# A change to a kernel

A Trainium2 kernel in Tile. Each change is traced through the code before it is run; then its result is given, and at the end why.

## The inputs

From the reference program:

~~~python
kernel_name = 'mk_xattn_ffn_d2_seqx_r4_82c9ed'
~~~

The reference program's inputs, by name, type and shape:

~~~text
x: float32 [16, 128, 512]
ctx_2048: float32 [16, 128, 512]
pos_BxS2: int32 [16, 128]
itok_BxS_4096_4607: int32 [16, 128]
L0_xattn_ln_w: float32 [512]
L0_xattn_ln_b: float32 [512]
L0_xattn_wq: float32 [2048, 512]
L0_xattn_wq_scale: float32 []
L0_xattn_q_in_scale: float32 [512]
L0_xattn_wqx: float32 [2048, 512]
L0_xattn_wqx_scale: float32 []
L0_xattn_qx_in_scale: float32 [512]
L0_xattn_wk: float32 [1024, 512]
L0_xattn_wk_scale: float32 []
L0_xattn_k_in_scale: float32 [512]
L0_xattn_wv: float32 [1024, 512]
L0_xattn_wv_scale: float32 []
L0_xattn_v_in_scale: float32 [512]
L0_xattn_w_kv_x: float32 [2048, 512]
L0_xattn_qln_w: float32 [128]
L0_xattn_qln_b: float32 [128]
L0_xattn_kln_w: float32 [128]
L0_xattn_kln_b: float32 [128]
L0_xattn_qxln_w: float32 [128]
L0_xattn_qxln_b: float32 [128]
L0_xattn_kxln_w: float32 [128]
L0_xattn_kxln_b: float32 [128]
L0_xattn_wproj: float32 [512, 4096]
L0_xattn_proj_w_scale: float32 []
L0_xattn_proj_in_scale: float32 []
L0_xattn_proj_smooth: float32 [4096]
L0_ffn_Wg: float32 [512, 8]
L0_ffn_w1: float32 [8, 512, 2048]
L0_ffn_w2: float32 [8, 2048, 512]
L1_xattn_Wq: float32 [2048, 512]
L1_xattn_Wk: float32 [512, 512]
L1_xattn_Wv: float32 [512, 512]
L1_xattn_Wo: float32 [512, 2048]
L1_xattn_q_norm_w: float32 [128]
L1_xattn_k_norm_w: float32 [128]
L1_ffn_router_w: float32 [8, 512]
L1_ffn_w1: float32 [8, 704, 512]
L1_ffn_w2: float32 [8, 512, 352]
~~~

## The kernel

This version passes the check below. Parts that the changes do not touch are left out, as marked.

~~~python
from contextlib import ExitStack
import numpy as np
import concourse.bass as bass
import concourse.tile as tile
from concourse import mybir
from concourse.masks import make_identity
from concourse._compat import with_exitstack
F32 = mybir.dt.float32
BF16 = mybir.dt.bfloat16
I32 = mybir.dt.int32
U32 = mybir.dt.uint32
U16 = mybir.dt.uint16
F32R = mybir.dt.float32r
AF = mybir.ActivationFunctionType
ALU = mybir.AluOpType
AX = mybir.AxisListType
PSUM = bass.MemoryType.PSUM
DRAM = bass.MemoryType.DRAM
P = 128
NB = 16
D = 512
NC = D // P
NH = 16
G0 = 8
G1 = 4
E = 8
SPAN = NB * P
CAP = 640
NBLK0 = CAP // P
FF0 = 2048
FF1 = 352
W_UNITS = 28
RAW_BUFS = 3
NBLK1 = (2 * SPAN + E * (P - 1)) // P
FW1 = NC * 2 * FF1
FW = FW1 + 3 * D
FP8_MAX = 448.0
SCALE = float(np.float32(1.0 / np.sqrt(128.0)))
TWO_PI = float(2.0 * np.pi)
TWO_PI_A = 6.28125
TWO_PI_B = float(np.float32(TWO_PI - TWO_PI_A))
TWO_PI_C = float(TWO_PI - TWO_PI_A - TWO_PI_B)
ROUND = 12582912.0
V_LNW, V_LNB, V_INS, V_SMOOTH, V_QLN, V_SCALARS, V_END = 0, 4, 8, 24, 56, 64, 70
QLN_W, QLN_B, KLN_W, KLN_B, QXLN_W, QXLN_B, KXLN_W, KXLN_B = range(V_QLN, V_QLN + 8)
S_WQ, S_WK, S_WV, S_WQX, S_PROJ_W, S_PROJ_IN = range(V_SCALARS, V_SCALARS + 6)
class InOrder:
    def __init__(self, tc, engine):
        self.tc, self.engine = tc, engine
    def __getattr__(self, name):
        call = getattr(self.engine, name)
        def emit(*args, **kwargs):
            return self.tc.keep_in_program_order(call(*args, **kwargs))
        return emit
class Engines:
    def __init__(self, tc, nc):
        self.tensor, self.vector = InOrder(tc, nc.tensor), InOrder(tc, nc.vector)
        self.scalar, self.gpsimd = InOrder(tc, nc.scalar), InOrder(tc, nc.gpsimd)
        self.sync = nc.sync
class Ops:
# ... lines 61 to 66 left out
        self.before = self.t(const, [P, P], F32, "before")
# ... lines 68 to 88 left out
    def t(self, pool, shape, dt, tag, bufs=None):
        self.uid += 1
        return pool.tile(shape, dt, name=f"{tag}_{self.uid}", tag=tag, bufs=bufs)
    def rsqrt(self, out, in_):
        self.nc.gpsimd.tensor_tensor(out, in_, self.mhalf[:, : in_.shape[1]], ALU.pow)
    def ln_stats(self, pool, in_, eps):
        nc = self.nc
        st = self.t(pool, [P, 6], F32, "ln_st", 2)
        mv = self.t(pool, [P, 2], F32, "ln_mv", 2)
        nc.vector.bn_stats(st, in_)
        nc.vector.bn_aggr(mv, st)
        rs = self.t(pool, [P, 1], F32, "ln_rs", 2)
        nc.vector.tensor_scalar(rs, mv[:, 1:2], eps, None, ALU.add)
        return mv, rs
    def layernorm(self, pool, out, in_, eps):
        mv, rs = self.ln_stats(pool, in_, eps)
        self.rsqrt(rs, rs)
        self.nc.vector.tensor_scalar(out, in_, mv[:, 0:1], rs, ALU.subtract, ALU.mult)
    def transpose4(self, psum, in_, n=4):
        ps = self.t(psum, [P, n, P], F32, "tr")
        for c in range(n):
            self.nc.tensor.transpose(ps[:, c, :], in_[:, c * P : (c + 1) * P], self.ident)
        return ps
class Router:
    def __init__(self, ops, pool, x_dram, w, probs, hi_first, rows, turned):
        nc = ops.nc
        self.ops, self.pool, self.x_dram = ops, pool, x_dram
# ... lines 116 to 120 left out
        self.table = t(pool, [P, 2 * P], F32, "r_table")
        nc.gpsimd.memset(self.table, 0.0)
        self.weight = t(pool, [P, NB, 2], F32, "r_weight")
# ... lines 124 to 128 left out
class Routing:
    def __init__(self, router, j, x, work, psum):
        self.r, self.j, self.x, self.work, self.psum = router, j, x, work, psum
    def tile(self, shape, dt, tag, bufs):
        return self.r.ops.t(self.work, shape, dt, tag, bufs)
    def stats(self):
        self.mv, self.rs = self.r.ops.ln_stats(self.work, self.x, 1e-5)
    def power(self):
        self.r.ops.rsqrt(self.rs, self.rs)
    def normed(self):
        nc, j = self.r.ops.nc, self.j
        self.xn = self.tile([P, D], F32, *self.r.rows)
        nc.vector.tensor_scalar(
            self.xn, self.x, self.mv[:, 0:1], self.rs, ALU.subtract, ALU.mult
        )
        nc.sync.dma_start(out=self.r.x_dram[j * P : (j + 1) * P, :], in_=self.xn)
    def turn(self):
        self.ps = self.r.ops.transpose4(self.psum, self.xn)
    def turned(self):
        self.xT = self.tile([P, NC, P], F32, *self.r.turned)
        self.r.ops.nc.scalar.copy(self.xT, self.ps)
    def logits(self):
        r = self.r
        self.pl = r.ops.t(self.psum, [P, D], F32, "mm")
        for c in range(NC):
            r.ops.nc.tensor.matmul(
                self.pl[:, :E], self.xT[:, c, :], r.w[:, c, :], start=(c == 0), stop=(c == NC - 1)
            )
    def top(self):
        nc = self.r.ops.nc
        self.v = self.tile([P, E], F32, "r_v", 2)
        self.mx = self.tile([P, E], F32, "r_mx", 2)
        self.s1 = self.tile([P, 4], F32, "r_s1", 2)
        if self.r.probs:
            nc.vector.tensor_reduce(self.s1[:, 0:1], self.pl[:, :E], AX.X, ALU.max, negate=True)
        else:
            nc.vector.tensor_copy(self.v, self.pl[:, :E])
            nc.vector.max(self.mx, self.v)
            nc.vector.tensor_scalar(self.s1[:, 0:1], self.mx[:, 0:1], -1.0, None, ALU.mult)
    def exps(self):
        nc, s1 = self.r.ops.nc, self.s1
        if self.r.probs:
            nc.scalar.activation(
                self.v, self.pl[:, :E], AF.Exp, bias=s1[:, 0:1], scale=1.0, accum_out=s1[:, 1:2]
            )
        else:
            nc.scalar.activation(
                s1[:, 1:2], self.mx[:, 1:2], AF.Exp, bias=s1[:, 0:1], scale=1.0
            )
    def choice(self):
# ... lines 179 to 190 left out
        ix = self.tile([P, E], U32, "r_ix", 2)
# ... lines 192 to 199 left out
        self.mask = self.tile([P, E], F32, "r_mask", 2)
        nc.vector.tensor_tensor(self.mask, oh[:, 0, :], oh[:, 1, :], ALU.add)
    def ranks(self):
        ops = self.r.ops
        self.pp = ops.t(self.psum, [P, D], F32, "mm")
        ops.nc.tensor.matmul(self.pp[:, :E], ops.before, self.mask, start=True, stop=False)
        ops.nc.tensor.matmul(self.pp[:, :E], ops.ones, self.r.macc, start=False, stop=True)
    def slots(self):
# ... lines 208 to 211 left out
        slots = self.tile([P, E], F32, "r_slots", 2)
        nc.vector.tensor_tensor(slots, self.pp[:, :E], r.base, ALU.add)
        prod = self.tile([P, 2, E], F32, "r_prod", 2)
# ... lines 215 to 217 left out
        slot = self.tile([P, 2], F32, "r_slot", 2)
# ... lines 219 to 222 left out
        si = self.tile([P, 3, 2], I32, "r_si", 2)
# ... lines 224 to 226 left out
        self.lohi = self.tile([P, 2, 2], F32, "r_lohi", 2)
        nc.vector.tensor_copy(self.lohi, si[:, 1:3, :])
    def onehots(self):
        r, j = self.r, self.j
        nc, iota = r.ops.nc, r.ops.iota
        first, second = (1, 0) if r.hi_first else (0, 1)
        self.one = self.tile([P, 2, P], F32, "r_one", 1)
        self.two = self.tile([P, 2, 2 * P], F32, "r_two", 1)
# ... lines 235 to 242 left out
    def entry(self):
        r = self.r
        self.pt = r.ops.t(self.psum, [P, D], F32, "mm")
        for k in range(2):
            r.ops.nc.tensor.matmul(
                self.pt[:, : 2 * P], self.one[:, k, :], self.two[:, k, :],
                start=(k == 0), stop=(k == 1),
            )
    def entered(self):
        r = self.r
        r.ops.nc.vector.tensor_tensor(r.table, r.table, self.pt[:, : 2 * P], ALU.add)
def project(ops, psum, xT, w, cols):
    ps = ops.t(psum, [P, D], F32, "mm")
    for c in range(NC):
        ops.nc.tensor.matmul(
            ps, xT[:, c, :], w[:, c, cols], start=(c == 0), stop=(c == NC - 1)
        )
    return ps
QUARTERS = ((1, 0), (1, 1), (0, 0), (0, 1))
KINDS = ("q", "k", "v", "qx")
MADE = (("qx",), ("k", "v"), ("q",), ())
WEIGHTS = ("k", "q0", "v", "q1", "p0", "p1")
BANKS0 = {"mm": 3, "tr": 2, "sc": 1, "pv": 1, "po": 1}
ORDER = (
# ... lines 267 to 278 left out
STEP_NAMES = {
# ... lines 280 to 283 left out
def first_head(quarter):
    half, part = QUARTERS[quarter]
    return half * NH + part * 8
def flat(a):
    return a.rearrange("p c t -> p (c t)")
def heads(a):
    return a.rearrange("p (h d) -> p h d", d=P)
class Layer0:
    def __init__(self, ops, args, x_dram, vec, router, small, wpool, work, dram, banks):
        nc, t = ops.nc, ops.t
        self.ops, self.args, self.x_dram, self.vec, self.router = ops, args, x_dram, vec, router
        self.wpool, self.work, self.banks = wpool, work, banks
# ... lines 296 to 313 left out
        for i, (col, scale, by) in enumerate((
            (QLN_W, S_WQ, SCALE), (QLN_B, None, SCALE), (KLN_W, S_WK, 1.0), (KLN_B, None, 1.0),
            (QXLN_W, S_WQX, SCALE), (QXLN_B, None, SCALE), (KXLN_W, None, 1.0),
            (KXLN_B, None, 1.0),
        )):
# ... lines 319 to 327 left out
        self.at = [{} for _ in range(4 * NB)]
    def is_pair(self, quarter, what):
        return QUARTERS[quarter][0] == 0 or what not in ("k", "v")
    def pieces_of(self, quarter, what):
        n = NC if self.is_pair(quarter, what) else NC // 2
        return [(quarter, what, i) for i in range(n)]
    def source(self, quarter, what):
        half, part = QUARTERS[quarter]
# ... lines 336 to 348 left out
    def mean(self, w):
        nc = self.ops.nc
        m = self.ops.t(self.wpool, [P, 4], F32, "mean", 3)
        nc.vector.tensor_reduce(m, heads(w), AX.X, ALU.add)
        nc.vector.tensor_scalar(m, m, 1.0 / P, None, ALU.mult)
        return m
    def centre(self, w, m):
        self.ops.nc.gpsimd.tensor_tensor(
            heads(w), heads(w), m.unsqueeze(2).to_broadcast([P, 4, P]), ALU.subtract
        )
    def prepare(self, quarter, what, i):
        ops, nc, t = self.ops, self.ops.nc, self.ops.t
# ... lines 361 to 375 left out
        def cut():
            made["cut"] = t(self.wpool, [P, D], F32, "cut", 2)
            nc.vector.tensor_scalar(
                made["cut"].bitcast(U32), raw.bitcast(U32), 12, 12, ALU.logical_shift_right,
                ALU.logical_shift_left,
            )
        def halves():
            w = self.w[quarter, what, i] = t(self.wpool, [P, 2, D], F32R, "w", W_UNITS)
            nc.scalar.copy(w[:, 0, :], made["cut"])
            nc.gpsimd.tensor_tensor(w[:, 1, :], raw, made["cut"], ALU.subtract)
# ... lines 386 to 394 left out
    def weight_step(self):
        if self.pieces and len(self.begun) < RAW_BUFS and self.units:
            self.units -= 1
            piece = self.pieces.pop(0)
            self.begun.append((piece, self.prepare(*piece)))
        if self.begun:
            piece, calls = self.begun.pop(0)
            calls.pop(0)()
            if calls:
                self.begun.append((piece, calls))
            else:
                self.finished.add(piece)
    def weight(self, quarter, what):
        pieces = self.pieces_of(quarter, what)
        while not all(p in self.finished for p in pieces):
            assert self.begun or self.units
            self.weight_step()
        return [self.w[p] for p in pieces]
    def used(self, n, what):
        quarter, b = divmod(n, NB)
        if b == NB - 1:
            self.units += len(self.pieces_of(quarter, what))
    def project(self, n, xT, what):
        quarter = n // NB
        ops, nc = self.ops, self.ops.nc
        ps = ops.t(self.banks, [P, D], F32, "mm")
        pair = self.is_pair(quarter, what)
        ws = [(u, i) for u in self.weight(quarter, what) for i in range(2)]
        for at, (u, i) in enumerate(ws):
# ... lines 424 to 428 left out
        return ps
    def squares(self, ps):
        nc, t = self.ops.nc, self.ops.t
        sq = t(self.work, [P, P], F32, "hn_sq", 2)
        ss = t(self.work, [P, 4], F32, "hn_ss", 4)
        for h in range(4):
            nc.scalar.activation(
                sq, ps[:, h * P : (h + 1) * P], AF.Square, accum_out=ss[:, h : h + 1]
            )
        return ss
    def head_rsqrt(self, ss, ws2):
        rs = self.ops.t(self.work, [P, 4], F32, "hn_rs", 4)
        self.ops.nc.gpsimd.tensor_scalar(rs, ss, ws2, 1e-5, ALU.mult, ALU.add)
        self.ops.rsqrt(rs, rs)
        return rs
    def head_scale(self, ps, rs, tag):
        out = self.ops.t(self.work, [P, D], F32, tag, 1 if tag == "kn" else 2)
        self.ops.nc.vector.tensor_tensor(
            heads(out), heads(ps), rs.unsqueeze(2).to_broadcast([P, 4, P]), ALU.mult
        )
        return out
    def affine(self, pt, col, tag, bufs):
        out = self.ops.t(self.work, [P, 4, P], F32, tag, bufs)
        self.ops.nc.scalar.activation(
            out, pt, AF.Identity, bias=self.lw[:, col + 1 : col + 2],
            scale=self.lw[:, col : col + 1],
        )
        return out
    def grid(self, y):
        nc = self.ops.nc
        m = self.ops.t(self.work, [P, 4, P], BF16, "q_m", 2)
        nc.vector.tensor_scalar(m.bitcast(U16), y.bitcast(U16), 0x7FFF, None, ALU.bitwise_and)
        nc.vector.tensor_scalar(m, m, 1.5 * 2.0**-6, 2.0**20, ALU.max, ALU.mult)
        return m
    def on_grid(self, engine, y, m):
        c = self.ops.t(self.work, [P, 4, P], F32, "q_c", 2)
        engine.tensor_tensor(c, y, m, ALU.add)
        return c
    def load(self, n):
        ops, nc, t, work, s = self.ops, self.ops.nc, self.ops.t, self.work, self.at[n]
# ... lines 469 to 484 left out
    def load_v(self, n):
        ops, t, s = self.ops, self.ops.t, self.at[n]
        quarter, b = divmod(n, NB)
        if QUARTERS[quarter][0] == 1:
            s["xv"] = t(self.work, [P, NC, P], F32, "xv", 2)
            ops.nc.sync.dma_start(out=s["xv"], in_=self.args["ctxT"][b])
        else:
            s["xv"] = t(self.work, [P, NC, P], F32R, "xv", 2)
            self.fetch("v", b, s["xv"])
    def load_x(self, n):
        quarter, b = divmod(n, NB)
        x = self.at[n]["xr"] = self.ops.t(self.work, [P, D], F32, "xr", 3)
        old = self.args["x"][b * P : (b + 1) * P, :] if quarter == 0 else self.x_dram[b]
        self.ops.nc.sync.dma_start(out=x, in_=old)
    def fetch(self, kind, b, out):
        self.ops.nc.sync.dma_start(out=flat(out).bitcast(F32), in_=self.kept[kind][b])
    def step(self, name, n):
        ops, nc, t, work = self.ops, self.ops.nc, self.ops.t, self.work
        quarter, b = divmod(n, NB)
        half = QUARTERS[quarter][0]
# ... lines 505 to 551 left out
    def norm_step(self, name, b, s):
        ops, nc, t, vec, x = self.ops, self.ops.nc, self.ops.t, self.vec, s["x"]
# ... lines 554 to 562 left out
        else:
            lnT = s["lnT"] = t(self.work, [P, NC, P], F32, "lnT", 2)
            for c in range(NC):
                nc.scalar.activation(
                    lnT[:, c, :], s["x_tr"][:, c, :], AF.Identity,
                    bias=vec[:, V_LNB + c : V_LNB + c + 1],
                    scale=vec[:, V_LNW + c : V_LNW + c + 1],
                )
            nc.sync.dma_start(out=self.kept["lnT"][b], in_=flat(lnT))
    def made_step(self, what, kind, b, s):
        ops, nc, t, work = self.ops, self.ops.nc, self.ops.t, self.work
# ... lines 574 to 579 left out
        elif what == "clip":
            y = s["y", kind]
            nc.gpsimd.tensor_scalar(y, y, FP8_MAX, -FP8_MAX, ALU.min, ALU.max)
        elif what == "msk":
            s["m", kind] = self.grid(s["y", kind])
# ... lines 585 to 593 left out
    def chunk_step(self, name, c, n, s):
        ops, nc, t, work = self.ops, self.ops.nc, self.ops.t, self.work
        quarter = n // NB
        half = QUARTERS[quarter][0]
        if name == "Qp":
            s["q_ps", c] = self.project(n, s["xq"], f"q{c}")
        elif name == "sqQ":
            s["q_ss", c] = self.squares(s["q_ps", c])
        elif name == "rsQ":
            i = 0 if half == 0 else 3
            s["q_rs", c] = self.head_rsqrt(s["q_ss", c], self.ws2[:, i : i + 1])
        elif name == "qn":
# ... lines 606 to 608 left out
        elif name == "qT":
            s["qT", c] = self.affine(s["q_tr", c], 0 if half == 0 else 4, "qT", 1)
        elif name == "sc":
            sc = s["sc", c] = t(self.banks, [P, 4, P], F32, "sc")
            for h in range(4):
                nc.tensor.matmul(
                    sc[:, h, :], s["qT", c][:, h, :], s["kT"][:, 2 * c + h // 2, :],
                    start=True, stop=True,
                )
        elif name == "nm":
            nm = s["nm", c] = t(work, [P, 4], F32, "sm_nm", 2)
            nc.vector.tensor_reduce(nm, s["sc", c], AX.X, ALU.max, negate=True)
        elif name == "exp":
            p = s["p", c] = t(work, [P, 4, P], F32, "p", 2)
            ss = s["ss", c] = t(work, [P, 4], F32, "sm_ss", 2)
            for h in range(4):
                nc.scalar.activation(
                    p[:, h, :], s["sc", c][:, h, :], AF.Exp, bias=s["nm", c][:, h : h + 1],
                    scale=1.0, accum_out=ss[:, h : h + 1],
                )
        elif name == "pn":
# ... lines 630 to 638 left out
        elif name == "pv":
            pv = s["pv", c] = t(self.banks, [P, 4, P], F32, "pv")
            for g in range(2):
                nc.tensor.matmul(
                    pv[:, 2 * g : 2 * g + 2, :], s["v"][:, (2 * c + g) * P : (2 * c + g + 1) * P],
                    s["pT", c][:, 2 * g : 2 * g + 2, :], start=True, stop=True,
# ... lines 645 to 652 left out
        elif name == "cm":
            y = s["cy", c]
            nc.vector.tensor_scalar(y, y, FP8_MAX, -FP8_MAX, ALU.min, ALU.max)
            s["cm", c] = self.grid(y)
        elif name == "ca":
# ... lines 658 to 661 left out
        elif name == "po":
            if c == 0:
                s["po"] = t(self.banks, [P, D], F32, "po")
            ws = self.weight(quarter, f"p{c}")
            for h in range(4):
                for i in range(2):
                    nc.tensor.matmul(
                        s["po"], s["cq", c][:, h, :], ws[h][:, i, :],
                        start=(c == 0 and h == 0 and i == 0), stop=(c == 1 and h == 3 and i == 1),
                    )
            self.used(n, f"p{c}")
    def run(self):
        lags = {name: lag for name, lag in ORDER}
        count = 0
        for period in range(4 * NB + max(lags.values())):
            for call, lag in (
                (self.load, 0), (self.load_v, lags["Vp"] - 1), (self.load_x, lags["xr"] - 1),
            ):
                if 0 <= period - lag < 4 * NB:
                    call(period - lag)
            for i, (name, lag) in enumerate(ORDER):
                if 0 <= period - lag < 4 * NB:
                    self.step(name, period - lag)
                count += 1
                if count % 3 == 0 and (period % NB < 7 or count % 2 == 0):
                    self.weight_step()
            for n in range(period - max(lags.values()) + 1):
                self.at[n].clear()
def layer0_attention(ops, tc, args, x_dram, vec, router):
    with ExitStack() as ctx:
        small = ctx.enter_context(tc.tile_pool(name="a_small", bufs=1))
        wpool = ctx.enter_context(tc.tile_pool(name="a_w", bufs=1))
        work = ctx.enter_context(tc.tile_pool(name="a_work", bufs=1))
        dram = ctx.enter_context(tc.tile_pool(name="a_dram", bufs=1, space=DRAM))
        psum = ctx.enter_context(tc.tile_pool(name="a_ps", bufs=1, space=PSUM))
        class Banks:
            def tile(self, shape, dt, name, tag, bufs=None):
                return psum.tile(shape, dt, name=name, tag=tag, bufs=BANKS0[tag])
        scheduled, ops.nc = ops.nc, Engines(tc, ops.nc)
        Layer0(ops, args, x_dram, vec, router, small, wpool, work, dram, Banks()).run()
        ops.nc = scheduled
def gather(ops, out, table, index):
    ops.nc.gpsimd.indirect_dma_start(
        out=out, out_offset=None, in_=table,
        in_offset=bass.IndirectOffsetOnAxis(ap=index, axis=0),
    )
def scatter_add(ops, table, index, in_):
    ops.nc.gpsimd.indirect_dma_start(
        out=table, out_offset=bass.IndirectOffsetOnAxis(ap=index, axis=0), in_=in_,
        in_offset=None, compute_op=ALU.add,
    )
def slot_rows(ops, pool, tokens, n):
    nc, t = ops.nc, ops.t
    ids = t(pool, [P, n], F32, "e_ids")
    nc.vector.tensor_scalar(ids, tokens, -1.0, None, ALU.add)
    source = t(pool, [P, n], I32, "e_source")
    nc.vector.tensor_scalar(source, ids, 0.0, None, ALU.max)
    behind = t(pool, [P, 1], F32, "e_behind")
    nc.vector.tensor_scalar(behind, ops.tok[:, 0:1], float(SPAN + 1), None, ALU.add)
    empty = t(pool, [P, n], F32, "e_empty")
    nc.vector.tensor_scalar(empty, ids, 0.0, behind, ALU.is_lt, ALU.mult)
    target = t(pool, [P, n], I32, "e_target")
    nc.vector.tensor_tensor(target, ids, empty, ALU.add)
    return source, target
def rows_behind(ops, pool, table):
    zero = ops.t(pool, [P, D], F32, "e_zero")
    ops.nc.gpsimd.memset(zero, 0.0)
    ops.nc.sync.dma_start(out=table[SPAN:, :], in_=zero)
def rope_tables(ops, args, pool, nw, rope_dram):
    nc, t = ops.nc, ops.t
    H = P // 2
    posi = t(pool, [P, 2, NB], I32, "posi")
    nc.sync.dma_start(out=posi, in_=args["pos"])
    inv = t(pool, [P, H], F32, "inv")
    nc.sync.dma_start(out=inv, in_=args["inv_freq"])
    posf = t(pool, [P, 2, NB], F32, "posf")
    nc.vector.tensor_copy(posf, posi)
    qw = t(pool, [P, P], F32, "qw")
    nc.vector.tensor_scalar(qw, nw[:, :P], SCALE, None, ALU.mult)
    kw = nw[:, P:]
    def batch(b):
        a = t(pool, [P, 2, H], F32, "rp_a", 2)
        for i in range(2):
            nc.vector.tensor_scalar(a[:, i, :], inv, posf[:, i, b : b + 1], None, ALU.mult)
        n = t(pool, [P, 2, H], F32, "rp_n", 2)
        nc.vector.tensor_scalar(n, a, 1.0 / TWO_PI, ROUND, ALU.mult, ALU.add)
        nc.vector.tensor_scalar(n, n, ROUND, None, ALU.subtract)
        for part in (TWO_PI_A, TWO_PI_B, TWO_PI_C):
            nc.vector.scalar_tensor_tensor(a, n, -part, a, ALU.mult, ALU.add)
        nc.vector.tensor_scalar(a, a, 3.1415925, -3.1415925, ALU.min, ALU.max)
        o = t(pool, [P, 2, 2, H], F32, "rp_o", 2)
        nc.scalar.activation(o[:, :, 1, :], a, AF.Sin)
        nc.scalar.activation(n, a, AF.Abs)
        nc.vector.tensor_scalar(n, n, -1.0, float(np.pi / 2), ALU.mult, ALU.add)
        nc.scalar.activation(o[:, :, 0, :], n, AF.Sin)
        r = t(pool, [P, 3, 2, P], F32, "rp_r", 2)
        for k, (i, w) in enumerate(((0, kw), (1, kw), (1, qw))):
            cos, sin = o[:, i, 0, :], o[:, i, 1, :]
            nc.gpsimd.tensor_tensor(r[:, k, 0, :H], cos, w[:, :H], ALU.mult)
            nc.gpsimd.tensor_tensor(r[:, k, 0, H:], cos, w[:, H:], ALU.mult)
            nc.vector.scalar_tensor_tensor(
                r[:, k, 1, :H], sin, -1.0, w[:, H:], ALU.mult, ALU.mult
            )
            nc.gpsimd.tensor_tensor(r[:, k, 1, H:], sin, w[:, :H], ALU.mult)
        nc.sync.dma_start(out=rope_dram[b], in_=r.rearrange("p i s h -> p (i s h)"))
    return [lambda b=b: batch(b) for b in range(NB)]
class Experts0:
    SLICES = FF0 // P
    def __init__(self, ops, tc, args, router, x_dram, sum_dram, work, psum):
        self.ops, self.args, self.work, self.psum = ops, args, work, psum
        self.x_dram, self.sum_dram = x_dram, sum_dram
        self.table = router.table
        self.source, self.target = slot_rows(ops, work, self.table[:, :P], P)
        rows_behind(ops, work, sum_dram)
        self.xT, self.g, self.w, self.h, self.outs = {}, {}, {}, {}, {}
    def column(self, e, b):
        return e * (SPAN // P) + b
    def fetch(self, e, b):
        g = self.g[e, b] = self.ops.t(self.work, [P, D], F32, "g", 4)
        col = self.column(e, b)
        gather(self.ops, g, self.x_dram, self.source[:, col : col + 1])
    def turn(self, e, b):
        if b == 0:
            self.xT[e] = self.ops.t(self.work, [P, NC, CAP], F32, "xT", 2)
        ps = self.ops.transpose4(self.psum, self.g.pop((e, b)))
        self.ops.nc.vector.tensor_copy(self.xT[e][:, :, b * P : (b + 1) * P], ps)
    def weights(self, e, f):
        nc, t = self.ops.nc, self.ops.t
        w1 = t(self.work, [P, NC, 256], F32, "w1", 3)
        nc.sync.dma_start(out=w1, in_=self.args["f0_w1"][e, f])
        w2 = t(self.work, [P, 2, D], F32, "w2", 3)
        nc.sync.dma_start(out=w2, in_=self.args["f0_w2"][e, f])
        self.w[e, f] = w1, w2
    def first(self, e, k):
        nc, t = self.ops.nc, self.ops.t
        if k % 2 == 0:
            self.weights(e, k // 2)
        w1, at = self.w[e, k // 2][0], k % 2 * P
        hT = self.h[e, k] = t(self.work, [P, CAP], F32, "hT", 3)
        half = CAP // 2
        for i in range(2):
            s = slice(i * half, i * half + half)
            ps = t(self.psum, [P, half], F32, f"h{i}")
            for c in range(NC):
                nc.tensor.matmul(
                    ps, w1[:, c, at : at + P], self.xT[e][:, c, s],
                    start=(c == 0), stop=(c == NC - 1),
                )
            if i:
                nc.vector.tensor_scalar(hT[:, s], ps, 0.0, None, ALU.max)
            else:
                nc.scalar.activation(hT[:, s], ps, AF.Relu)
    def second(self, e, k):
        nc, t = self.ops.nc, self.ops.t
        if k == 0:
            self.outs[e] = [t(self.psum, [P, D], F32, f"o{b}") for b in range(NBLK0)]
        hT, w2 = self.h.pop((e, k)), self.w[e, k // 2][1]
        for b in range(NBLK0):
            nc.tensor.matmul(
                self.outs[e][b], hT[:, b * P : (b + 1) * P], w2[:, k % 2, :],
                start=(k == 0), stop=(k == self.SLICES - 1),
            )
            if k == self.SLICES - 1:
                self.result(e, b)
    def result(self, e, b):
        nc = self.ops.nc
        y = self.ops.t(self.work, [P, D], F32, "y", 5)
        col = self.column(e, b)
        weight = self.table[:, P + col : P + col + 1]
        if b % 2:
            nc.vector.tensor_scalar(y, self.outs[e][b], weight, None, ALU.mult)
        else:
            nc.scalar.activation(y, self.outs[e][b], AF.Copy, scale=weight)
        scatter_add(self.ops, self.sum_dram, self.target[:, col : col + 1], y)
    def run(self, extra):
        for b in range(NBLK0):
            self.fetch(0, b)
            self.turn(0, b)
        steps = [(e, k) for e in range(E) for k in range(self.SLICES)]
        for i, (e, k) in enumerate(steps):
            self.first(e, k)
            if i:
                self.second(*steps[i - 1])
            if e + 1 < E and k % 2 == 0:
                b = k // 2 - 2
                if 0 <= b + 2 < NBLK0:
                    self.fetch(e + 1, b + 2)
                if 0 <= b < NBLK0:
                    self.turn(e + 1, b)
            if i >= 4 and extra:
                extra.pop(0)()
        self.second(*steps[-1])
def layer0_experts(ops, tc, args, router, x_dram, sum_dram, extra):
    with ExitStack() as ctx:
        work = ctx.enter_context(tc.tile_pool(name="b_work", bufs=1))
        psum = ctx.enter_context(tc.tile_pool(name="b_ps", bufs=1, space=PSUM))
        scheduled, ops.nc = ops.nc, Engines(tc, ops.nc)
        Experts0(ops, tc, args, router, x_dram, sum_dram, work, psum).run(extra(work))
        ops.nc = scheduled
ORDER1 = (
    ("pn1", 5), ("rtb", 8), ("ex02", 5), ("rsl", 7), ("Qp1", 4), ("Qb0", 4), ("Qtr3", 5),
    ("QT3", 5), ("Ks1", 4), ("Qa0", 4), ("pv0", 5), ("rlh", 7), ("Qsq1", 4), ("Pt01", 5),
    ("ex12", 5), ("PT01", 5), ("sc13", 5), ("Pt11", 5), ("po3", 6), ("Qs0", 4), ("pn2", 5),
    ("PT11", 5), ("Qp2", 4), ("nm13", 5), ("oT0", 5), ("xr", 6), ("Pt12", 5), ("PT12", 5),
    ("sc03", 5), ("nm03", 5), ("Qsq2", 4), ("Qrs1", 4), ("lnp", 3), ("Ktr1", 4), ("pv1", 5),
    ("KT1", 4), ("ex13", 5), ("Pt02", 5), ("Qrs2", 4), ("Qtr0", 4), ("Qn1", 4), ("ex03", 5),
    ("Qn2", 4), ("Qb1", 4), ("Qa2", 4), ("QT0", 4), ("Qa1", 4), ("Vp0", 4), ("Qs1", 4), ("rn1", 6),
    ("sc10", 4), ("PT02", 5), ("pn3", 5), ("Kp0", 3), ("V0", 4), ("lnn", 3), ("sc00", 4),
    ("nm10", 4), ("rp1", 6), ("Ksq0", 3), ("trX", 3), ("rn2", 6), ("Qtr1", 4), ("hT", 3),
    ("ex10", 4), ("QT1", 4), ("Qb2", 4), ("Qp3", 4), ("Qs2", 4), ("Qtr2", 4), ("po0", 5),
    ("Krs0", 3), ("nm00", 4), ("Pt13", 5), ("ldx", 0), ("ex00", 4), ("oT1", 5), ("sc11", 4),
    ("QT2", 4), ("Kn0", 3), ("trR", 6), ("pv2", 5), ("Qsq3", 4), ("Kb0", 3), ("PT13", 5),
    ("Vp1", 3), ("rxT", 6), ("V1", 3), ("oT2", 5), ("Ka0", 3), ("pn0", 4), ("sc01", 4),
    ("Qrs3", 4), ("nm11", 4), ("Qn3", 4), ("Ks0", 3), ("nm01", 4), ("Pt10", 4), ("Pt03", 5),
    ("Qa3", 4), ("rl", 6), ("ex11", 4), ("Kp1", 3), ("rmx", 6), ("rex", 6), ("sc02", 4),
    ("Qp0", 3), ("Qb3", 4), ("PT10", 4), ("Qs3", 4), ("Ksq1", 3), ("Krs1", 3), ("ln1", 2),
    ("Kn1", 3), ("ex01", 4), ("Kb1", 3), ("Qsq0", 3), ("Ktr0", 3), ("Qrs0", 3), ("po1", 5),
    ("ren", 7), ("Ka1", 3), ("PT03", 5), ("nm02", 4), ("rch", 6), ("sc12", 4), ("pv3", 5),
    ("Pt00", 4), ("Qn0", 3), ("oT3", 5), ("nm12", 4), ("KT0", 3), ("PT00", 4), ("rpl", 6),
    ("po2", 5),
)
class Layer1:
    def __init__(self, ops, args, x_rows, w, rope_dram, router, out, work, banks):
        self.ops, self.args, self.x_rows, self.rope_dram = ops, args, x_rows, rope_dram
        self.wq, self.wk, self.wv, self.wo = w
        self.router, self.out, self.work, self.banks = router, out, work, banks
        self.at = [{} for _ in range(NB)]
    def load_first(self, b):
        t, nc, s = self.ops.t, self.ops.nc, self.at[b]
        s["cT"] = t(self.work, [P, NC, P], F32, "cT", 2)
        nc.sync.dma_start(out=s["cT"], in_=self.args["ctxT"][b])
        s["rp"] = t(self.work, [P, 3, 2, P], F32, "rp", 3)
        nc.sync.dma_start(out=s["rp"].rearrange("p i s h -> p (i s h)"), in_=self.rope_dram[b])
    def load_x(self, b, tag, bufs):
        s = self.at[b]
        s[tag] = self.ops.t(self.work, [P, D], F32, tag, bufs)
        self.ops.nc.sync.dma_start(out=s[tag], in_=self.x_rows[b])
    def step(self, name, b):
        s = self.at[b]
        if name in STEP_NAMES:
            if name == "rn1":
                s["job"] = Routing(self.router, b, s["xr"], self.work, self.banks)
            getattr(s["job"], STEP_NAMES[name])()
        elif name in ("ldx", "ln1", "lnp", "lnn", "trX", "hT", "xr"):
            self.token_step(name, b, s)
        elif name[0] in "KV":
# ... lines 908 to 912 left out
    def token_step(self, name, b, s):
        ops, nc, t = self.ops, self.ops.nc, self.ops.t
# ... lines 915 to 924 left out
        elif name == "trX":
            s["x_tr"] = ops.transpose4(self.banks, s["xn"])
        elif name == "hT":
            s["hT"] = t(self.work, [P, NC, P], F32, "hT", 2)
            nc.scalar.copy(s["hT"], s["x_tr"])
        else:
            nc.vector.tensor_tensor(s["xr"], s["xr"], s["po"], ALU.add)
            nc.sync.dma_start(out=self.out[b * P : (b + 1) * P, :], in_=s["xr"])
    def rotation(self, name, s, key, i):
        ops, nc, t, work = self.ops, self.ops.nc, self.ops.t, self.work
        H = P // 2
        if name == "sq":
            sq = t(work, [P, P], F32, "rms_sq", 2)
            ss = s["ss", key] = t(work, [P, 4], F32, "rms_ss", 4)
            for h in range(4):
                nc.scalar.activation(
                    sq, s["ps", key][:, h * P : (h + 1) * P], AF.Square,
                    accum_out=ss[:, h : h + 1],
                )
# ... lines 944 to 947 left out
        elif name == "n":
            n = s["n", key] = t(work, [P, 4, P], F32, "qn", 2)
            nc.vector.tensor_tensor(
                n, heads(s["ps", key]), s["rs", key].unsqueeze(2).to_broadcast([P, 4, P]), ALU.mult
            )
        elif name == "a":
# ... lines 954 to 958 left out
        elif name == "b":
            r = s["b", key] = t(work, [P, 4, P], F32, "rb", 2)
            for lo, hi in ((slice(0, H), slice(H, P)), (slice(H, P), slice(0, H))):
                sw = s["rp"][:, i, 1, lo]
                nc.gpsimd.tensor_tensor(
# ... lines 964 to 970 left out
    def key_step(self, name, r, b, s):
        ops, nc, t = self.ops, self.ops.nc, self.ops.t
        src = s["hT"] if r and name in ("Kp", "Vp") else s["cT"]
        if name == "Kp":
            s["ps", "k", r] = project(ops, self.banks, src, self.wk, slice(0, D))
        elif name == "Vp":
            s["vp", r] = project(ops, self.banks, src, self.wv, slice(0, D))
        elif name == "V":
            if "v" not in s:
# ... lines 980 to 985 left out
        else:
            if name == "Ksq":
                s["ps", ("k", r)] = s["ps", "k", r]
            self.rotation(name[1:], s, ("k", r), r)
    def query_step(self, name, c, s):
        ops = self.ops
        if name == "p":
            s["ps", c] = project(ops, self.banks, s["hT"], self.wq, slice(c * D, (c + 1) * D))
        elif name == "T":
            s["qT", c] = ops.t(self.work, [P, 4, P], F32, "qT", 2)
            ops.nc.scalar.copy(s["qT", c], s["tr", c])
        else:
            self.rotation(name, s, c, 2)
    def chunk_step(self, name, c, b, s):
        ops, nc, t, work = self.ops, self.ops.nc, self.ops.t, self.work
        what, i = name[:2], int(name[2]) if len(name) > 2 else 0
        if what == "sc":
            sc = s["sc", c, i] = t(self.banks, [P, 2, 2 * P], F32, "sc")
            for h in range(2):
                nc.tensor.matmul(
                    sc[:, h, :], s["qT", c][:, 2 * i + h, :], s["kT"][:, c, :],
                    start=True, stop=True,
                )
        elif what == "nm":
            nm = s["nm", c, i] = t(work, [P, 2], F32, "sm_nm", 4)
            nc.vector.tensor_reduce(nm, s["sc", c, i], AX.X, ALU.max, negate=True)
        elif what == "ex":
            if ("p", c) not in s:
                s["p", c] = t(work, [P, 4, 2 * P], F32, "p", 2)
                s["sm", c] = t(work, [P, 4], F32, "sm_ss", 2)
            for h in range(2):
                nc.scalar.activation(
                    s["p", c][:, 2 * i + h, :], s["sc", c, i][:, h, :], AF.Exp,
                    bias=s["nm", c, i][:, h : h + 1], scale=1.0,
                    accum_out=s["sm", c][:, 2 * i + h : 2 * i + h + 1],
                )
# ... lines 1022 to 1027 left out
        elif what == "Pt":
            pp = s["pp", c, i] = t(self.banks, [P, 4, P], F32, "tr")
            for h in range(4):
                nc.tensor.transpose(
                    pp[:, h, :], s["p", c][:, h, i * P : (i + 1) * P], ops.ident
                )
# ... lines 1034 to 1038 left out
        elif what == "pv":
            pv = s["pv", c] = t(self.banks, [P, 4, P], F32, "pv")
            for r in range(2):
                nc.tensor.matmul(
                    pv, s["v"][:, r, c * P : (c + 1) * P], s["pT", c][:, r],
                    start=(r == 0), stop=(r == 1),
# ... lines 1045 to 1048 left out
        else:
            if c == 0:
                s["po"] = t(self.banks, [P, D], F32, "po")
            for h in range(4):
                nc.tensor.matmul(
                    s["po"], s["oT", c][:, h, :], self.wo[:, 4 * c + h, :],
                    start=(c == 0 and h == 0), stop=(c == 3 and h == 3),
                )
    def run(self):
        lags = dict(ORDER1)
        last = max(lags.values())
        for period in range(NB + last):
            for b, call in (
                (period - lags["Kp0"] + 1, self.load_first),
                (period - lags["xr"] + 1, lambda b: self.load_x(b, "xr", 3)),
            ):
                if 0 <= b < NB:
                    call(b)
            for name, lag in ORDER1:
                if 0 <= period - lag < NB:
                    self.step(name, period - lag)
            if period >= last:
                self.at[period - last].clear()
def layer1_attention(ops, tc, args, x_rows, w, rope_dram, router, out):
    with ExitStack() as ctx:
        work = ctx.enter_context(tc.tile_pool(name="c_work", bufs=1))
        psum2 = ctx.enter_context(tc.tile_pool(name="c_ps", bufs=2, space=PSUM))
        psum1 = ctx.enter_context(tc.tile_pool(name="c_ps1", bufs=1, space=PSUM))
        class Banks:
            def tile(self, shape, dt, name, tag, bufs=None):
                pool = psum1 if tag in ("pv", "po") else psum2
                return pool.tile(shape, dt, name=name, tag=tag)
        scheduled, ops.nc = ops.nc, Engines(tc, ops.nc)
        Layer1(ops, args, x_rows, w, rope_dram, router, out, work, Banks()).run()
        ops.nc = scheduled
class Blocks1:
    def __init__(self, ops, tc, args, router, x_dram, out, small, work, psum):
        self.ops, self.tc, self.args, self.router = ops, tc, args, router
        self.x_dram, self.out, self.work, self.psum = x_dram, out, work, psum
        nc, t = ops.nc, ops.t
        self.w = t(small, [P, E, FW], F32, "e_w")
        for e in range(E):
            rows = slice(e * P, (e + 1) * P)
            nc.sync.dma_start(out=self.w[:, e, :FW1], in_=args["f1_w1"][rows, :])
            nc.sync.dma_start(out=self.w[:, e, FW1:], in_=args["f1_w2"][rows, :])
        rows_behind(ops, small, out)
        self.tables(small)
        self.at = [{} for _ in range(NBLK1)]
    def tables(self, small):
        ops, nc, t, router = self.ops, self.ops.nc, self.ops.t, self.router
# ... lines 1099 to 1111 left out
        blocks = t(small, [P, E], F32, "blocks")
# ... lines 1113 to 1149 left out
        self.weight = t(small, [P, NBLK1], F32, "e_weight")
        nc.vector.tensor_copy(self.weight, pi[:, P : P + NBLK1])
        self.source, self.target = slot_rows(ops, small, pi[:, :NBLK1], NBLK1)
    def gather(self, j, s):
        s["g"] = self.ops.t(self.work, [P, D], F32, "g", 4)
        gather(self.ops, s["g"], self.x_dram, self.source[:, j : j + 1])
    def register(self, j, s):
        last = min(j, E - 1)
        loads, values = self.plain.values_load_multi_w_load_instructions(
            self.col[0:1, j : j + 1], engines=(mybir.EngineType.PE,), min_val=0,
            max_val=last * FW,
            skip_runtime_bounds_check_because="block j is of one of the first j + 1 experts",
        )
        for i in loads:
            self.tc.keep_in_program_order(i)
        s["col"] = values[0]
        s["w"] = self.w[:, : last + 1, :].rearrange("p e f -> p (e f)")
    def columns(self, s, k, at, n):
        return s["w"][:k, bass.ds(s["col"] + at, n)]
    def turn(self, j, s):
        s["x_tr"] = self.ops.transpose4(self.psum, s["g"])
    def turned(self, j, s):
        s["xT"] = self.ops.t(self.work, [P, NC, P], F32, "xT", 2)
        self.ops.nc.vector.tensor_copy(s["xT"], s["x_tr"])
    def first(self, j, s, k):
        ps = s["h", k] = self.ops.t(self.psum, [P, FF1], F32, f"h{k}")
        for c in range(NC):
            self.ops.nc.tensor.matmul(
                ps, s["xT"][:, c, :], self.columns(s, P, (2 * c + k) * FF1, FF1),
                start=(c == 0), stop=(c == NC - 1),
            )
    def gate(self, j, s):
        s["act"] = self.ops.t(self.work, [P, FF1], F32, "act", 2)
        self.ops.nc.scalar.activation(s["act"], s["h", 0], AF.Silu)
    def product(self, j, s):
        self.ops.nc.vector.scalar_tensor_tensor(
            s["act"], s["act"], self.weight[:, j : j + 1], s["h", 1], ALU.mult, ALU.mult
        )
    def turn_act(self, j, s):
        py = s["a_tr"] = self.ops.t(self.psum, [P, 4, P], F32, "tr")
        for c, n in enumerate((P, P, FF1 - 2 * P)):
            self.ops.nc.tensor.transpose(
                py[:n, c, :], s["act"][:, c * P : c * P + n], self.ops.ident
            )
    def turned_act(self, j, s):
        nc, rest = self.ops.nc, FF1 - 2 * P
        s["aT"] = self.ops.t(self.work, [P, 3, P], F32, "aT", 2)
        nc.scalar.copy(s["aT"][:, 0:2, :], s["a_tr"][:, 0:2, :])
        nc.vector.tensor_copy(s["aT"][:rest, 2, :], s["a_tr"][:rest, 2, :])
    def second(self, j, s):
        s["po"] = self.ops.t(self.psum, [P, D], F32, "po")
        for c, n in enumerate((P, P, FF1 - 2 * P)):
            self.ops.nc.tensor.matmul(
                s["po"], s["aT"][:n, c, :], self.columns(s, n, FW1 + c * D, D),
                start=(c == 0), stop=(c == 2),
            )
    def result(self, j, s):
        s["y"] = self.ops.t(self.work, [P, D], F32, "y", 3)
        self.ops.nc.scalar.copy(s["y"], s["po"])
    def add(self, j, s):
        scatter_add(self.ops, self.out, self.target[:, j : j + 1], s["y"])
    def run(self):
        self.plain, self.ops.nc = self.ops.nc, Engines(self.tc, self.ops.nc)
        order = (
            (self.gather, 0), (self.register, 2), (self.first, 3, 0), (self.turn_act, 4),
            (self.turned_act, 4), (self.gate, 3), (self.first, 3, 1), (self.product, 3),
            (self.turn, 2), (self.turned, 2), (self.second, 4), (self.result, 4), (self.add, 4),
        )
        for period in range(NBLK1 + 4):
            for step, lag, *more in order:
                j = period - lag
                if 0 <= j < NBLK1:
                    step(j, self.at[j], *more)
        self.ops.nc = self.plain
def layer1_experts(ops, tc, args, router, x_dram, out):
    with ExitStack() as ctx:
        small = ctx.enter_context(tc.tile_pool(name="d_small", bufs=1))
        work = ctx.enter_context(tc.tile_pool(name="d_work", bufs=1))
        psum = ctx.enter_context(tc.tile_pool(name="d_ps", bufs=2, space=PSUM))
        Blocks1(ops, tc, args, router, x_dram, out, small, work, psum).run()
@with_exitstack
def xattn_moe_two_layers(ctx: ExitStack, tc: tile.TileContext, args, out):
    nc = tc.nc
    const = ctx.enter_context(tc.tile_pool(name="const", bufs=1))
    dram = ctx.enter_context(tc.tile_pool(name="dram", bufs=1, space=DRAM))
    ops = Ops(nc, tc, const)
# ... lines 1236 to 1245 left out
    x_dram = t(dram, [SPAN + P, D], F32, "x_dram")
    x_rows = [x_dram[b * P : (b + 1) * P, :] for b in range(NB)]
    rope_dram = [t(dram, [P, 6 * P], F32, f"rope{b}") for b in range(NB)]
    rpool0 = ctx.enter_context(tc.tile_pool(name="r0", bufs=1))
    rpool1 = ctx.enter_context(tc.tile_pool(name="r1", bufs=1))
# ... lines 1251 to 1253 left out
    with tc.tile_pool(name="c_w", bufs=1) as wpool:
# ... lines 1255 to 1258 left out
        def ahead(work):
            loads = [(wk, args["Wk"]), (wv, args["Wv"])]
            for c in range(4):
                s = slice(c * D, (c + 1) * D)
                loads.append((wq[:, :, s], args["Wq"][:, :, s]))
            for c in range(4):
                h = slice(4 * c, 4 * c + 4)
                loads.append((wo[:, h, :], args["Wo"][:, h, :]))
            calls = rope_tables(ops, args, work, nw, rope_dram)
            return calls + [lambda a=a: nc.sync.dma_start(out=a[0], in_=a[1]) for a in loads]
# ... lines 1269 to 1275 left out
    def rows(w):
        return f(w.T.reshape(w.shape[1] // P, P, w.shape[0]).transpose(1, 0, 2))
    def cols(v):
        return v.reshape(-1, P).T
# ... lines 1280 to 1289 left out
    steps = np.arange(0, P, 2, dtype=np.float32) / np.float32(P)
    inv_freq = np.float32(1.0) / np.power(np.float32(10000.0), steps)
    w2 = i["L1_ffn_w2"].transpose(0, 2, 1)
    w2 = np.concatenate([w2, np.zeros((E, 3 * P - FF1, D), w2.dtype)], axis=1)
# ... lines 1294 to 1320 left out
def kernel(**inputs):
# ... lines 1322 to 1325 left out
    args = {
        k: nc.dram_tensor(f"in_{k}", a.shape, mybir.dt.from_np(a.dtype), kind="ExternalInput").ap()
        for k, a in arrays.items()
    }
    out = nc.dram_tensor("out_x", (SPAN + P, D), F32, kind="ExternalOutput").ap()
# ... lines 1331 to 1335 left out
~~~

## The check

Each version is built for the chip and then run in the instruction-level simulator with its race detector on. The run must end, and the outputs must be finite and agree with the reference within bounds. A version can fail by a data race, a semaphore race, a deadlock, NaN or inf, wrong values, a read of memory that it has not written, or a refusal by the build. The simulator fills memory that was never written with NaN and refuses most reads of bytes that still belong to an earlier tile. Tile gives a tile its slot at its first write; tiles of one tag take their slots in the order in which the code first writes them, while other ready work may be reordered; a deadlock over slots is found when the kernel is built.

## Change 1, to the kernel above

~~~diff
--- before.py
+++ after.py
@@ -774,6 +774,10 @@
         self.source, self.target = slot_rows(ops, work, self.table[:, :P], P)
         rows_behind(ops, work, sum_dram)
         self.xT, self.g, self.w, self.h, self.outs = {}, {}, {}, {}, {}
+        full = ops.t(work, [P, E], I32, "full")
+        last = self.table[:, :P].rearrange("p (e b) -> p e b", e=E)[:, :, NBLK0 - 1]
+        ops.nc.vector.tensor_scalar(full, last, 0.0, None, ALU.is_gt)
+        self.full = full
     def column(self, e, b):
         return e * (SPAN // P) + b
     def fetch(self, e, b):
@@ -793,55 +797,78 @@
         nc.sync.dma_start(out=w2, in_=self.args["f0_w2"][e, f])
         self.w[e, f] = w1, w2
     def first(self, e, k):
-        nc, t = self.ops.nc, self.ops.t
         if k % 2 == 0:
             self.weights(e, k // 2)
+        self.h[e, k] = self.ops.t(self.work, [P, CAP], F32, "hT", 3)
+        self.inner(e, k, 0, slice(0, CAP - P))
+    def inner(self, e, k, i, s):
+        nc = self.ops.nc
         w1, at = self.w[e, k // 2][0], k % 2 * P
-        hT = self.h[e, k] = t(self.work, [P, CAP], F32, "hT", 3)
-        half = CAP // 2
-        for i in range(2):
-            s = slice(i * half, i * half + half)
-            ps = t(self.psum, [P, half], F32, f"h{i}")
-            for c in range(NC):
-                nc.tensor.matmul(
-                    ps, w1[:, c, at : at + P], self.xT[e][:, c, s],
-                    start=(c == 0), stop=(c == NC - 1),
-                )
-            if i:
-                nc.vector.tensor_scalar(hT[:, s], ps, 0.0, None, ALU.max)
-            else:
-                nc.scalar.activation(hT[:, s], ps, AF.Relu)
-    def second(self, e, k):
+        if i == 0:
+            self.hs[0] = self.ops.t(self.psum, [P, s.stop - s.start], F32, f"h{i}")
+        ps = self.hs[i]
+        for c in range(NC):
+            nc.tensor.matmul(
+                ps, w1[:, c, at : at + P], self.xT[e][:, c, s],
+                start=(c == 0), stop=(c == NC - 1),
+            )
+    def second(self, e, k, blocks):
         nc, t = self.ops.nc, self.ops.t
-        if k == 0:
-            self.outs[e] = [t(self.psum, [P, D], F32, f"o{b}") for b in range(NBLK0)]
-        hT, w2 = self.h.pop((e, k)), self.w[e, k // 2][1]
-        for b in range(NBLK0):
+        hT, w2 = self.h[e, k], self.w[e, k // 2][1]
+        for b in blocks:
+            if k == 0 and b < NBLK0 - 1:
+                self.outs[e, b] = t(self.psum, [P, D], F32, f"o{b}")
             nc.tensor.matmul(
-                self.outs[e][b], hT[:, b * P : (b + 1) * P], w2[:, k % 2, :],
+                self.outs[e, b], hT[:, b * P : (b + 1) * P], w2[:, k % 2, :],
                 start=(k == 0), stop=(k == self.SLICES - 1),
             )
-            if k == self.SLICES - 1:
-                self.result(e, b)
     def result(self, e, b):
         nc = self.ops.nc
         y = self.ops.t(self.work, [P, D], F32, "y", 5)
         col = self.column(e, b)
         weight = self.table[:, P + col : P + col + 1]
         if b % 2:
-            nc.vector.tensor_scalar(y, self.outs[e][b], weight, None, ALU.mult)
+            nc.vector.tensor_scalar(y, self.outs[e, b], weight, None, ALU.mult)
         else:
-            nc.scalar.activation(y, self.outs[e][b], AF.Copy, scale=weight)
+            nc.scalar.activation(y, self.outs[e, b], AF.Copy, scale=weight)
         scatter_add(self.ops, self.sum_dram, self.target[:, col : col + 1], y)
     def run(self, extra):
+        nc = self.ops.nc
         for b in range(NBLK0):
             self.fetch(0, b)
             self.turn(0, b)
         steps = [(e, k) for e in range(E) for k in range(self.SLICES)]
+        loads, flags = self.plain.values_load_multi_w_load_instructions(
+            self.full[0:1, :], engines=(mybir.EngineType.PE,), min_val=0, max_val=1,
+            skip_runtime_bounds_check_because="a comparison",
+        )
+        for i in loads:
+            self.tc.keep_in_program_order(i)
+        self.hs = [None, self.ops.t(self.psum, [P, P], F32, "h1")]
+        last = self.ops.t(self.psum, [P, D], F32, "o4")
+        nc.vector.memset(self.hs[1], 0.0)
+        nc.vector.memset(last, 0.0)
+        for e in range(E):
+            self.outs[e, NBLK0 - 1] = last
+        tail = slice(CAP - P, CAP)
         for i, (e, k) in enumerate(steps):
             self.first(e, k)
+            nc.scalar.activation(self.h[e, k][:, : CAP - P], self.hs[0], AF.Relu)
             if i:
-                self.second(*steps[i - 1])
+                self.second(*steps[i - 1], range(NBLK0 - 1))
+            pt = slice(0)
+            for arm in self.tc.Switch({mybir.EngineType.PE: flags[e]}, 2):
+                if arm:
+                    self.inner(e, k, 1, tail)
+            nc.vector.tensor_scalar(self.h[e, k][:, tail], self.hs[1], 0.0, None, ALU.max)
+            if i:
+                pe, pk = steps[i-1]
+                for arm in self.tc.Switch({mybir.EngineType.PE: flags[pe]}, 2):
+                    if arm:
+                        self.second(pe, pk, (NBLK0 - 1,))
+                if pk == self.SLICES - 1:
+                    for b in range(NBLK0):
+                        self.result(pe, b)
             if e + 1 < E and k % 2 == 0:
                 b = k // 2 - 2
                 if 0 <= b + 2 < NBLK0:
@@ -850,13 +877,18 @@
                     self.turn(e + 1, b)
             if i >= 4 and extra:
                 extra.pop(0)()
-        self.second(*steps[-1])
+        e, k = steps[-1]
+        self.second(e, k, range(NBLK0))
+        for b in range(NBLK0):
+            self.result(e, b)
 def layer0_experts(ops, tc, args, router, x_dram, sum_dram, extra):
     with ExitStack() as ctx:
         work = ctx.enter_context(tc.tile_pool(name="b_work", bufs=1))
         psum = ctx.enter_context(tc.tile_pool(name="b_ps", bufs=1, space=PSUM))
         scheduled, ops.nc = ops.nc, Engines(tc, ops.nc)
-        Experts0(ops, tc, args, router, x_dram, sum_dram, work, psum).run(extra(work))
+        job = Experts0(ops, tc, args, router, x_dram, sum_dram, work, psum)
+        job.plain, job.tc = scheduled, tc
+        job.run(extra(work))
         ops.nc = scheduled
 ORDER1 = (
     ("pn1", 5), ("rtb", 8), ("ex02", 5), ("rsl", 7), ("Qp1", 4), ("Qb0", 4), ("Qtr3", 5),
~~~

### Trace

**Step 1. Hunks.**
- Hunk 1 (`__init__`): new SBUF tile `full` [P, 8] I32, written on VectorE from `table` columns `e*16 + 4`.
- Hunk 2: `first` computes columns 0:512 of hT only; the new `inner` allocates `h0` as [P, 512] and uses a fixed `hs[1]` for the tail; `second` takes a block list, stops popping `self.h`, and keys `outs` by (e, b); `result` reads `outs[e, b]`. `run` loads 8 flags into PE registers, allocates `h1` [P,128] and `o4` [P,512] once, memsets both, and puts the block-4 matmuls in PE-only `tc.Switch` arms.
- Hunk 3: the final `second` over all five blocks, five `result` calls, and `job.plain`, `job.tc` set before `run`.

**Step 2. The flag.** `column(e, b) = e*16 + b`. The rearrange of 128 columns with e=8 gives b=16, so index 4 is column `e*16+4`, block 4 of expert e. `slot_rows` computes `ids = tokens - 1`, so 0 marks an empty slot and `is_gt 0` marks a filled one. Only `full[0:1, :]` is loaded, which is partition 0. The passing code gathers block b by `source[:, col]`, and with `base` plus rank as the slot, partition 0 of block 4 is slot 512, the first to be filled. The lines of `slots` and `onehots` that fix this layout are left out.

The operand is F32 in, I32 out, SBUF, on VectorE; `source` in `slot_rows` has that form, and 0.0 or 1.0 converts exactly. `table` is written by the memset and by `entered` before this phase.

**Step 3. Names.** `self.hs` is set in `run` before the first `first` call. `self.plain` and `self.tc` are set before `job.run(extra(work))`. `nc = self.ops.nc` is the in-order wrapper. `pt = slice(0)` is unused. No name is read before it exists.

**Step 4. PSUM banks of `b_ps` (bufs=1).** `tr` [P,4,128] fp32 is 2048 B, one bank. `h0` is 512×4 = 2048 B, one bank. `h1` is 512 B, padded to a bank. `o0`–`o4` take five banks. The total is 8 of 8, as before. The Trainium skill, "PSUM — Partial Sum Buffer", limits one matmul output to one bank of 512 fp32 columns; `h0` is exactly 512.

**Step 5. Slots by hand.**
- i=0 (e=0,k=0): `h0` written, Relu into hT(0,0)[:, :512], Switch, max into hT(0,0)[:, 512:640].
- i=1: a new `h0` needs the Relu of i=0, which depends only on PE work already issued. `second(0,0, 0..3)` allocates `o0`–`o3` with `start=True`.
- i=16 (e=1,k=0): `second(0,15, 0..3)` stops the groups, the Switch on `flags[0]` ends block 4, then five results.
- i=17: `second(1,0)` allocates new `o0`–`o3`; the results emitted at i=16 release them.
- i=127 and after: `second(7,15, range(5))` has k=15, so nothing is allocated, and `outs[7,4]` is `last`.

`hT` has 3 slots. hT(i-1) is last read in the second Switch of step i, and hT(i+2) is first written two steps later. `w1`/`w2` pair f is last read at step 2f+2 and its slot is reused at step 2f+6. `y` has 5 slots for 5 results. No cycle over slots forms.

**Step 6. Both arms taken (flag 1).** `inner(e,k,1,tail)` writes `hs[1]` with `start=(c == 0)`, overwriting the memset zeros or the previous step's data. The reader is `tensor_scalar(self.h[e,k][:, tail], self.hs[1], ...)`. `last` gets `start=(k == 0)` at (e,0), accumulates through k=15, and is read by `result(e,4)` on ScalarE since 4 % 2 = 0. Each group owns its bank, so one group's start flag clears no other group's bits. The values equal those of the old code.

**Step 7. Arms skipped (flag 0).** Is unwritten or non-finite PSUM read? `hs[1]` and `last` were both memset to 0.0 on VectorE, with a 4-byte dtype, which is a legal PSUM write. Later they hold an earlier expert's finite data under the same tile name. The max writes the whole hT tail on every step, outside the arm.

`result(e,4)` scales `last` by the table's weight column, which is 0 from the memset for empty slots. `target` for an empty slot is `-1 + tok + SPAN + 1`, which lands in the rows from 2048 on that `rows_behind` zeroes. Real rows get nothing.

**Step 8. The unconditional final matmul.** `second(7,15, range(5))` writes `last` with `start=False` even when `flags[7]` is 0, so no group has been opened for expert 7. Does this give NaN or a wrong row?
- The same skill page states that a matmul without the first flag adds where the bit is set and overwrites where it is clear, and that 0 is the one seed safe either way.
- If no expert ever took the arm, `last` holds zeros, and both cases give the finite product.
- If an earlier expert took it, the bits are set and the product adds onto that expert's finite sum.
- The lhsT hT(7,15)[:, tail] was written by the max.

Going by the values alone, the result is finite in every case, is multiplied by weight 0, and goes to the dump rows. With `flags[7]` = 1 it is the proper last member of the group.

**Step 9. Ordering around the arms.** Four of the pairs that cross engines:
- the VectorE memsets before the first PE write;
- the PE write of `hs[1]` in an arm before the VectorE max;
- that max before the next step's PE write;
- the ScalarE read of `last` at i=16 before the PE write at i=17.

Each pair is an access to one named tile, and Tile derives waits from tile access history. The new element is that the producer sits in an arm that only PE dispatches, so a skipped arm must still advance PE's count for the waiting VectorE and ScalarE instructions. The Trainium skill does not say how `tc.Switch` does this. The call names PE as the only engine given a value, and the arms hold only matmuls: `inner` with i=1 allocates nothing, and `second` with b=4 fails `b < NBLK0 - 1`. No tile gets its first write inside an arm, since the memsets come first.

**Step 10. Neighbours and removed waits.** The Relu of 512 columns reads `h0` on ScalarE while VectorE reads `h1`; these are different banks. The memsets have no tensor input. The max has one PSUM input. Moving `result` out of `second` drops no dependency, since each result still reads its `outs` tile after the stopping matmul in program order. Eight flag registers stay live on PE over 255 Switch blocks, and the matmuls in the arms go through `keep_in_program_order`. Whether the builder accepts both is not decided by any printed line.

**Step 11. Weighing.** The printed lines show no certain fault: the banks total 8, the slots do not cycle, and skipped arms read memset or finite data that goes to dump rows with zero weight. The riskiest new access is the read of `last` and `hs[1]` after a skipped arm, together with the final `start=False` matmul. The read is closed by `nc.vector.memset(self.hs[1], 0.0)` and `nc.vector.memset(last, 0.0)`. What remains possible is a builder refusal of the PE-only Switch around in-order matmuls, or some refusal of an accumulation group that spans arms, and after that a semaphore miscount on skipped arms. The forecast is a pass, with moderate confidence.

Verdict before the run: it passes the check (chance of passing: 57 in 100).

### Result

The version passed the check.

## Why change 1 passed

A near version read memory that it had not written, or went out of bounds:

~~~text
RuntimeError: Attempt to read data for psum tensor h1_4748_16698 (id: 1067) accessed memory that's potentially conflicting with
  - h1_4743_16674 (line 91, id: 1065)
~~~

From that version to this one:

~~~diff
--- before.py
+++ after.py
@@ -805,5 +805,7 @@
         nc = self.ops.nc
         w1, at = self.w[e, k // 2][0], k % 2 * P
-        ps = self.hs[i] = self.ops.t(self.psum, [P, s.stop - s.start], F32, f"h{i}")
+        if i == 0:
+            self.hs[0] = self.ops.t(self.psum, [P, s.stop - s.start], F32, f"h{i}")
+        ps = self.hs[i]
         for c in range(NC):
             nc.tensor.matmul(
@@ -815,5 +817,5 @@
         hT, w2 = self.h[e, k], self.w[e, k // 2][1]
         for b in blocks:
-            if k == 0:
+            if k == 0 and b < NBLK0 - 1:
                 self.outs[e, b] = t(self.psum, [P, D], F32, f"o{b}")
             nc.tensor.matmul(
@@ -843,5 +845,10 @@
         for i in loads:
             self.tc.keep_in_program_order(i)
-        self.hs = [None, None]
+        self.hs = [None, self.ops.t(self.psum, [P, P], F32, "h1")]
+        last = self.ops.t(self.psum, [P, D], F32, "o4")
+        nc.vector.memset(self.hs[1], 0.0)
+        nc.vector.memset(last, 0.0)
+        for e in range(E):
+            self.outs[e, NBLK0 - 1] = last
         tail = slice(CAP - P, CAP)
         for i, (e, k) in enumerate(steps):
~~~

The weak place is the pair of PSUM tiles whose matmuls sit inside `tc.Switch` arms while their readers stay outside: `tensor_scalar(self.h[e, k][:, tail], self.hs[1], ...)` and `result(pe, b)` for block 4.

In the near version `inner` allocated a new `h1` tile on every call with `i == 1`, and `second` a new `o4` at `k == 0`. Both were inside an arm. That arm held the only writes of the `h1` tile, and arms on the same flag held all writes of `o4` except the final matmul of expert 7. With a flag of 0 the arm is skipped, and the outside reader touches a slot that still belongs to the earlier tile of the tag. The message shows this: a read of `h1_4748_16698` conflicts with `h1_4743_16674`. It does not name the reading instruction, which is likely the VectorE max, the only printed reader of `h1` in `Experts0`.

The deciding rule comes from the message: for most reads, the bytes must have been last written under the tile's own name. This version allocates `hs[1]` and `last` once and writes them outside any arm with `memset(self.hs[1], 0.0)` and `memset(last, 0.0)`. The guards `if i == 0` and `b < NBLK0 - 1` stop reallocation.

After a skipped arm the contents are zeros or finite leftovers, and `slot_rows` sends empty slots to the rows from `SPAN` on. The `o4` half was not run separately, and neither version was run on a chip.

The trace in hindsight. The forecast was right. Steps 7 and 9 decided it: both tiles are memset outside the arms, and no tile gets its first write inside an arm. The counts hold: 8 banks, column `e*16+4`, and 128 + 127 = 255 Switch blocks.

Step 2's "slot 512" and the zero weight for empty slots in steps 7 and 8 rested on left-out lines of `slots` and `onehots`.

The pass settles that the builder accepts the PE-only Switch and eight live flags, and that a group spanning arms is accepted. The race detector found nothing unordered. The near version's message makes it likely that these inputs do skip an arm.

To carry over. When a change moves a tile's writes into a runtime-skipped arm while a reader stays outside, check that the tile is allocated once outside the arm and written there under that name. Then follow the stale value from a skipped arm to where it lands.
